# A change to a kernel

A Trainium2 kernel in raw Bass for eight cores. Each change is traced through the code before it is run; then its result is given, and at the end why.

## The inputs

The reference program's inputs, by name, type and shape, before any split over the cores:

~~~text
L0_attn_hidden_states: float32 [2, 4096, 2048]
L0_attn_Wq: float32 [2048, 2048]
L0_attn_Wk: float32 [2048, 512]
L0_attn_Wv: float32 [2048, 512]
L0_attn_Wo: float32 [2048, 2048]
L0_ffn_gate_w: int32 [8192, 2048]
L0_ffn_gate_scale: float32 [8192]
L0_ffn_up_w: int32 [8192, 2048]
L0_ffn_up_scale: float32 [8192]
L0_ffn_down_w: int32 [2048, 8192]
L0_ffn_down_scale: float32 [2048]
~~~

## The kernel

This version passes the check below. Parts that the changes do not touch are left out, as marked.

~~~python
import contextlib
import numpy as np
import ml_dtypes
import concourse.bass as bass
import concourse.mybir as mybir
from concourse.bass_utils import run_bass_kernel_spmd
F32 = mybir.dt.float32
BF16 = mybir.dt.bfloat16
F16 = mybir.dt.float16
I32 = mybir.dt.int32
U16 = mybir.dt.uint16
AF = mybir.ActivationFunctionType
ALU = mybir.AluOpType
AX = mybir.AxisListType
B, S, D = 2, 4096, 2048
HQ, HKV, HD = 16, 4, 128
NCORES = 8
T = 1024
HALO = 512
TK = T + HALO
KC = D // 128
IC = 8192 // 128
NQT = T // 128
EPS = 1e-5
BIG = 1.0e30
HALF = 32
NP = IC // 2
HP = NP // 2
FIN = 12
NIT = HQ * NQT
NPR = 8
LAG = 13
PLAG = 11
NQU = 28
SB0 = 16512
KB = 1024
def build_nc():
    nc = bass.Bass("TRN2", target_bir_lowering=False)
    x_own = nc.dram_tensor("x_own", [KC, 128, T], F32, kind="ExternalInput")
    x_halo = nc.dram_tensor("x_halo", [128, KC * HALO], F32, kind="ExternalInput")
    x_res = nc.dram_tensor("x_res", [NQT, 128, D], F32, kind="ExternalInput")
    masks = nc.dram_tensor("masks", [128, 512], BF16, kind="ExternalInput")
    later = nc.dram_tensor("later", [128, 128], U16, kind="ExternalInput")
    parts = nc.dram_tensor("parts", [128, 1024], BF16, kind="ExternalInput")
    wq_os = nc.dram_tensor("wq_os", [HQ, 128, 2048], F32, kind="ExternalInput")
    wk_os = nc.dram_tensor("wk_os", [HKV, 128, 2048], F32, kind="ExternalInput")
    wv_ks = nc.dram_tensor("wv_ks", [KC, 128, 512], F32, kind="ExternalInput")
    wo_bs = nc.dram_tensor("wo_bs", [4, 128, HQ * 512], F32, kind="ExternalInput")
    wg_is = nc.dram_tensor("wg_is", [IC, 128, 2048], I32, kind="ExternalInput")
    wu_is = nc.dram_tensor("wu_is", [IC, 128, 2048], I32, kind="ExternalInput")
    wd_bs = nc.dram_tensor("wd_bs", [4, 16, 128, 2048], I32, kind="ExternalInput")
    gu_scl = nc.dram_tensor("gu_scl", [128, 128], F32, kind="ExternalInput")
    d_scl = nc.dram_tensor("d_scl", [128, D], F32, kind="ExternalInput")
    ident = nc.dram_tensor("ident", [128, 128], BF16, kind="ExternalInput")
    y1s = nc.dram_tensor("y1s", [NQT, 128, D], F32)
    y_out = nc.dram_tensor("y", [NQT, 128, D], F32, kind="ExternalOutput")
    def at(name, cols, dt, off):
        return nc.alloc_sbuf_tensor_at(name, [128, cols], dt, offset=SB0 + off)
# ... lines 59 to 80 left out
    yA, yC = at("yA", KC * 512, F16, 80 * KB), at("yC", KC * 512, F16, 96 * KB)
    yT3, yT2, yT4 = [at(n, 8 * 512, F16, o * KB) for n, o in (("yT3", 32), ("yT2", 48), ("yT4", 40))]
    y1b = [at(f"y1b{i}", D, F16, (112, 116, 40, 44)[i % 4] * KB) for i in range(8)]
    raw_off = [136, 140, 144, 148, 160, 164, 112, 116]
    raw = [at(f"raw{i}", 2048, F16, raw_off[i] * KB) for i in range(8)]
    cmb_off = [152, 154, 168, 170, 156, 158] + [172 + 2 * i for i in range(6)]
    cmb = [at(f"cmb{i}", 1024, F16, cmb_off[i] * KB) for i in range(12)]
    ra, rb, rc, rd = [[at(f"{n}_{m}", 512, F32, (o + 2 * m) * KB) for m in range(2)]
# ... lines 89 to 114 left out
    def hcols(c, a, n):
        return ht[c // 4][:, T * (c % 4) + a:T * (c % 4) + a + n]
    with contextlib.ExitStack() as ctx:
        ps = [ctx.enter_context(nc.psum_tensor(f"ps{i}", [128, 1024], F32)) for i in range(4)]
        def bank(b):
            return ps[b // 2][:, 512 * (b % 2):512 * (b % 2) + 512]
        def sem(name):
            return ctx.enter_context(nc.semaphore(name))
# ... lines 123 to 131 left out
        ld_gu = [sem(f"ld_gu{i}") for i in range(8)]
# ... lines 133 to 140 left out
        pe_wo, pe_m, pe_wd, pe_dt, pe_f = (sem("pe_wo"), sem("pe_m"), sem("pe_wd"), sem("pe_dt"), sem("pe_f"))
# ... lines 142 to 145 left out
        ve_wo, ve_bn, ve_ag, ve_eps, ve_rs, ve_nm, ve_y7 = (sem("ve_wo"), sem("ve_bn"), sem("ve_ag"), sem("ve_eps"),
                                                            sem("ve_rs"), sem("ve_nm"), sem("ve_y7"))
        ve_t3, ve_t2, ve_t4, ve_t1, ve_cw, ve_s = (sem("ve_t3"), sem("ve_t2"), sem("ve_t4"), sem("ve_t1"),
                                                   sem("ve_cw"), sem("ve_s"))
        ve_b, ve_u2, ve_u3, ve_c21, ve_u4, ve_c22, ve_c12 = (sem("ve_b"), sem("ve_u2"), sem("ve_u3"), sem("ve_c21"),
                                                             sem("ve_u4"), sem("ve_c22"), sem("ve_c12"))
        ve_h, ve_cd, ve_dx, ve_da, ve_cf = sem("ve_h"), sem("ve_cd"), sem("ve_dx"), sem("ve_da"), sem("ve_cf")
        ac_p, ac_exp, ac_q, ac_sd, ac_y1, ac_cw, ac_a, ac_sil, ac_yn = (
            sem("ac_p"), sem("ac_exp"), sem("ac_q"), sem("ac_sd"), sem("ac_y1"), sem("ac_cw"), sem("ac_a"),
            sem("ac_sil"), sem("ac_yn"))
# ... lines 156 to 159 left out
        def qunit(u):
            if u < 4:
                return u, 1
            return 4 + (u - 4) // 8 * 4 + u % 4, (u - 4) // 4 % 2
        Q2, Q3, Q1, Q4 = 0, 2, 4, 6
        def rslot(p, m, r):
            return 4 * (p % 2) + 2 * r + m
        def cslot(p, q, m):
            return (8 * p + q + m) % 12
        def cfree(e, p, k):
            c = 8 * p + k
            if c >= 12:
                q, kk = (c - 12) // 8, (c - 12) % 8
                e.wait_ge(pe_m, 14 * q + (4, 5, 6, 7, 10, 11, 12, 13)[kk] + 1)
            elif k in (2, 3) or c >= 6:
                e.wait_ge(pe_wo, 32)
        def wpos(b, j):
            if (b, j) == (0, 7):
                return 9
            if b == 1 and j < 2:
                return 7 + j
            return 8 * b + j
# ... lines 182 to 184 left out
        WA = 32
        NW = len(slabs)
        @block.tensor
        def _(t):
            def free(b, r):
                if r == 2 or r == 3:
                    t.wait_ge(ve_p, 8 * (r - 1) + b + 1)
                elif b % 2 == 0:
                    t.wait_ge(ve_p, (0, 4, 0, 0, 24)[r] + b // 2 + 1)
                else:
                    t.wait_ge(ac_p, (0, 4, 0, 0, 8)[r] + b // 2 + 1)
            for q in range(2):
                for k in range(8 * q, 8 * q + 8):
                    t.wait_ge(ld_xv[k], 32)
                    for j in range(8):
# ... lines 200 to 203 left out
                        if k == 8 * q + 7:
                            mm.then_inc(pe_p, 1)
                for g in range(HKV):
                    t.wait_ge(ld_wk[q][min(g, 2)], 16 if g < 2 else 32)
# ... lines 208 to 236 left out
            def values(m):
                g, qt = m // 8, m % 8
                t.wait_ge(ve_part, 2 * m + 2)
                if m >= 1:
                    t.wait_ge(ac_pv, m)
                for b in range(5):
                    vo = 512 * (qt + b) + 128 * g
                    mm = t.matmul(bank(6), vT[:, vo:vo + 128],
                                  pT[m % 3][:, 512 * b:512 * b + 512], start=(b == 0), stop=(b == 4))
                mm.then_inc(pe_pv, 1)
            def wo_tile(b, j):
                if j == 0 or (b, j) == (1, 2):
                    t.wait_ge(ld_wo[b % 2], (64, 128, 128)[b - 1])
                if b > 1:
                    t.wait_ge(ve_wo, wpos(b - 1, j) + 1)
                elif j < 4 or j == 7:
                    t.wait_ge(ac_exp, NIT)
                elif j < 6:
                    t.wait_ge(ve_wo, wpos(0, j + 2) + 1)
                else:
                    t.wait_ge(ac_pv, NIT // 4)
                for h in range(HQ):
                    mm = t.matmul(bank(j), attn[:, T * h + 128 * j:T * h + 128 * j + 128],
                                  wo[b % 2][:, 512 * h:512 * h + 512], start=(h == 0), stop=(h == HQ - 1))
                mm.then_inc(pe_wo, 1)
            t.wait_ge(ld_msk, 64)
            for n in range(NIT + 16):
                if n < NIT:
# ... lines 265 to 284 left out
                    if qt < 4:
                        mm = t.matmul(far, idn[:, :], msk[:, 0:128], start=False, stop=True)
                    mm.then_inc(pe_sc, 1)
                if n == NIT + 12:
                    wo_tile(1, 0)
                    wo_tile(1, 1)
                    values(NIT // 4 - 1)
                if n < 4 * NQU:
# ... lines 293 to 302 left out
                    if n % 4 == 3:
                        mm.then_inc(pe_q, 1)
                else:
                    j, part = (n - 4 * NQU) // 4, n % 4
                    if part == 0:
# ... lines 308 to 310 left out
                        else:
                            t.wait_ge(ve_wo, j - 1)
                    if part == 3:
                        t.wait_ge(ac_pv, 25 + j)
                    for h in range(4 * part, 4 * part + 4):
                        mm = t.matmul(bank(4 + j % 2), attn[:, T * h + 128 * j:T * h + 128 * j + 128],
                                      wo[0][:, 512 * h:512 * h + 512], start=(h == 0), stop=(h == HQ - 1))
                    if part == 3:
                        mm.then_inc(pe_wo, 1)
                if n >= LAG and n % 4 == LAG % 4 and n - LAG < NIT - 4:
                    values((n - LAG) // 4)
            for b in range(1, 4):
                for j in range(2 if b == 1 else 0, NQT):
                    wo_tile(b, j)
            def empty(p, x):
                if p % HP == 0 and x < 8:
                    if p == 0:
                        t.wait_ge(ve_wo, 24 + x + 1)
                    else:
                        t.wait_ge(ve_dx, 24 + x + 1)
                    return
                q, y = (14 * p + x - 8) // 14, (14 * p + x - 8) % 14
                reader = (ac_a, ve_b, ve_u2, ve_u3, ve_c21, ve_c22, ve_c12)[y // 2]
                t.wait_ge(reader, 2 * q + y % 2 + 1)
            def product(p, x, w, y):
                for k in range(8):
                    mm = t.matmul(bank((14 * p + x) % 8), w[:, 128 * k:128 * k + 128],
                                  y[:, 512 * k:512 * k + 512], start=(k == 0), stop=(k == 7))
                mm.then_inc(pe_m, 1)
            def pair(p):
                for m in range(2):
                    t.wait_ge(ac_cw, 2 * p + m + 1)
                    empty(p, m)
                    if p == 0 and m == 0:
                        for j in range(4):
                            t.wait_ge(ld_tr[j], 16)
                    product(p, m, raw[rslot(p, m, 0)][:, 0:1024], yA[:, 0:4096])
                for m in range(2):
                    empty(p, 2 + m)
                    product(p, 2 + m, raw[rslot(p, m, 0)][:, 1024:2048], yA[:, 4096:8192])
                for m in range(2):
                    t.wait_ge(ve_s, 8 * p + 2 + m + 1)
                    empty(p, 4 + m)
                    if p == 0 and m == 0:
                        t.wait_ge(ve_t2, 4)
                    product(p, 4 + m, cmb[cslot(p, Q2, m)], yT2)
                for m in range(2):
                    t.wait_ge(ve_s, 8 * p + 4 + m + 1)
                    empty(p, 6 + m)
                    if p == 0 and m == 0:
                        t.wait_ge(ve_t3, 4)
                    product(p, 6 + m, cmb[cslot(p, Q3, m)], yT3)
                for m in range(2):
                    t.wait_ge(ve_cw, 2 * p + m + 1)
                    empty(p, 8 + m)
                    if p == 0 and m == 0:
                        t.wait_ge(ve_t4, 1)
                    product(p, 8 + m, raw[rslot(p, m, 1)][:, 1024:2048], yT4)
                for m in range(2):
                    t.wait_ge(ve_s, 8 * p + m + 1)
                    empty(p, 10 + m)
                    if p == 0 and m == 0:
                        t.wait_ge(ve_t1, 1)
                    product(p, 10 + m, cmb[cslot(p, Q1, m)], yC[:, 0:4096])
                for m in range(2):
                    t.wait_ge(ve_s, 8 * p + 6 + m + 1)
                    empty(p, 12 + m)
                    if p == 0 and m == 0:
                        for j in range(4, NQT):
                            t.wait_ge(ld_tr[j], 16 if j < NQT - 1 else 32)
                    product(p, 12 + m, cmb[cslot(p, Q4, m)], yC[:, 4096:8192])
            def down(lo, hi, q):
                for d in range(lo, hi):
                    _, b, ss = stages[d]
                    for n, s in enumerate(ss):
                        w = first_slab[d] + n
                        t.wait_ge(ve_cd, w + 1)
                        if d == lo:
                            t.wait_ge(ve_h, 4 * (q - HP) + 4 + 8 * (s - 8 * lo // 4) + 8)
                        for j in range(8):
                            if n == 0:
                                if d > lo:
                                    t.wait_ge(ve_dx, 8 * (d - 1) + j + 1)
                                elif j < 2:
                                    t.wait_ge(ve_u3, 2 * q + j + 1)
                                elif j < 4:
                                    t.wait_ge(ve_c21, 2 * q + j - 1)
                                elif j < 6:
                                    t.wait_ge(ve_c22, 2 * q + j - 3)
                                else:
                                    t.wait_ge(ve_c12, 2 * q + j - 5)
                            for c in range(4):
                                mm = t.matmul(bank(j), hcols((4 * s + c) % HALF, 128 * j, 128),
                                              wd[w % 4][:, 512 * c:512 * c + 512],
                                              start=(n == 0 and c == 0), stop=(n == len(ss) - 1 and c == 3))
                            if n == len(ss) - 1:
                                mm.then_inc(pe_dt, 1)
                            if n < len(ss) - 1 and j == 7:
                                mm.then_inc(pe_wd, 1)
            for p in range(HP):
                pair(p)
            down(0, 4, HP - 1)
            for p in range(HP, NP):
                pair(p)
            down(4, 8, NP - 1)
            for j in range(NQT):
                for b in range(4):
                    for s in range(3):
                        if j == 0:
                            t.wait_ge(ve_cf, 3 * b + s + 1)
                        if s == 0:
                            if j < 2:
                                t.wait_ge(ve_dx, 56 + 4 * j + b + 1)
                            else:
                                t.wait_ge(ve_fx, 4 * (j - 2) + b + 1)
# ... lines 426 to 431 left out
                    if (j, b) == (NQT - 1, 3):
                        t.wait_ge(ve_fx, 25)
                        for q in range(2):
                            for c in range(FIN):
                                w = wdf[9 + c // 4][:, 512 * (c % 4) + 256 * q:512 * (c % 4) + 256 * q + 256]
                                mm = t.matmul(bank(7 - 7 * q)[:, 0:256],
                                              hcols(20 + c, 128 * j, 128), w, start=(c == 0), stop=(c == FIN - 1))
                            mm.then_inc(pe_f, 1)
                    else:
                        mm.then_inc(pe_f, 1)
        def slab_read(e, w):
            d, _, _ = slabs[w]
            if w == first_slab[d] + len(stages[d][2]) - 1:
                e.wait_ge(pe_dt, 8 * d + 8)
            else:
                e.wait_ge(pe_wd, w + 1 - d)
        @block.vector
        def _(v):
            def cen2(p, m):
                r = rslot(p, m, 1)
                v.wait_ge(ld_gu[r], 16 * (p // 2 + 1))
                v.tensor_scalar(raw[r][:, :], raw[r][:, :], -128.0, None, ALU.add).then_inc(ve_cw, 1)
            def quarter(p, m, i, k):
                return raw[rslot(p, m, i - 1)][:, 1024 * (k - 1):1024 * k]
            def sum1(p, m):
                v.wait_ge(ve_cw, 2 * p + m + 1)
                cfree(v, p, Q1 + m)
                if p > 0:
                    v.wait_ge(ve_s, 8 * p)
                v.tensor_tensor(cmb[cslot(p, Q1, m)][:, :], quarter(p, m, 2, 1), quarter(p, m, 2, 2),
                                ALU.add).then_inc(ve_s, 1)
            def sum2(p, m):
                v.wait_ge(ac_cw, 2 * p + m + 1)
                v.wait_ge(ve_s, 8 * p + m + 1)
                cfree(v, p, Q2 + m)
                v.tensor_tensor(cmb[cslot(p, Q2, m)][:, :], cmb[cslot(p, Q1, m)][:, :], quarter(p, m, 1, 1),
                                ALU.subtract).then_inc(ve_s, 1)
            def sum3(p, m):
                cfree(v, p, Q3 + m)
                v.tensor_tensor(cmb[cslot(p, Q3, m)][:, :], quarter(p, m, 1, 1), quarter(p, m, 2, 1),
                                ALU.subtract).then_inc(ve_s, 1)
            def sum4(p, m):
                v.wait_ge(ve_s, 8 * p + 2 + m + 1)
                cfree(v, p, Q4 + m)
                v.tensor_tensor(cmb[cslot(p, Q4, m)][:, :], quarter(p, m, 1, 2), cmb[cslot(p, Q2, m)][:, :],
                                ALU.subtract).then_inc(ve_s, 1)
            def cen_wd(w):
                v.wait_ge(ld_wd[w % 4], 16 * (w // 4 + 1))
                v.tensor_scalar(wd[w % 4][:, :], wd[w % 4][:, :], -128.0, None, ALU.add).then_inc(ve_cd, 1)
            def cen_wf(n):
                v.wait_ge(ld_wf[n // 6], 96)
                v.tensor_scalar(wdf[n][:, :], wdf[n][:, :], -128.0, None, ALU.add).then_inc(ve_cf, 1)
            for j in range(0, 8, 2):
                v.wait_ge(pe_p, j + 1)
# ... lines 486 to 515 left out
            def add_wo(b, j):
                if b == 0:
                    v.wait_ge(ld_xr0[j], 16)
                else:
                    v.wait_ge(ld_xr[b - 1][j // 4], 64)
                v.wait_ge(pe_wo, wpos(b, j) + 1)
                sl = Sx[j][:, 512 * b:512 * b + 512]
                v.tensor_tensor(sl, sl, bank(j if b > 0 else 4 + j % 2), ALU.add).then_inc(ve_wo, 1)
            def far_keys(m):
                for r in range(4):
                    v.wait_ge(ld_pt[4 * (m % 2) + r], 16 * (m // 2 + 1))
                if m >= 3:
                    v.wait_ge(pe_pv, m - 2)
                v.tensor_tensor(pT[m % 3][:, 0:512], pT[m % 3][:, 2048:2560], prt[:, 512:1024],
                                ALU.mult).then_inc(ve_part, 1)
            def own_keys(m):
                v.wait_ge(ve_part, 2 * m + 1)
                v.tensor_tensor(pT[m % 3][:, 2048:2560], pT[m % 3][:, 2048:2560], prt[:, 0:512],
                                ALU.mult).then_inc(ve_part, 1)
# ... lines 535 to 572 left out
            for n in range(NQT):
                v.wait_ge(ld_xr[2][n // 4], 64)
                v.wait_ge(pe_wo, 24 + n + 1)
                sl = Sx[n][:, 1536:2048]
                v.tensor_tensor(sl, sl, bank(n), ALU.add).then_inc(ve_wo, 1)
                v.wait_ge(ve_wo, 24 + n + 1)
                v.bn_stats(bst[n][:, 18:24], sl).then_inc(ve_bn, 1)
                v.wait_ge(ve_bn, 24 + n + 1)
# ... lines 581 to 588 left out
            v.tensor_scalar(y1b[NQT - 1][:, 1024:2048], Sx[NQT - 1][:, 1024:2048], rs1[NQT - 1][:, :], nm1[NQT - 1][:, :],
                            ALU.mult, ALU.add).then_inc(ve_y7, 1)
            def tok(buf, j):
                return buf.rearrange("p (k q) -> p k q", k=8)[:, :, 128 * j:128 * j + 128]
            yB11, yB21 = yA[:, 0:4096], yA[:, 4096:8192]
            yB12, yB22 = yC[:, 0:4096], yC[:, 4096:8192]
            def t3_t2(j):
                v.wait_ge(ld_tr[4 + j], 16 if j < 3 else 32)
                v.tensor_tensor(tok(yT3[:, :], j), tok(yB22, j), tok(yB12, j), ALU.subtract).then_inc(ve_t3, 1)
                v.wait_ge(ve_t3, j + 1)
                if j == 0:
                    for i in range(4):
                        v.wait_ge(ld_tr[i], 16)
                v.tensor_tensor(tok(yT2[:, :], j), tok(yT3[:, :], j), tok(yB11, j), ALU.add).then_inc(ve_t2, 1)
            def c11(p, m):
                v.wait_ge(pe_m, 14 * p + 2 + m + 1)
                v.wait_ge(ac_a, 2 * p + m + 1)
                if p > 0:
                    if m == 0:
                        v.wait_ge(ac_sil, 4 * p - 3)
                    else:
                        v.wait_ge(ve_h, 4 * p - 3)
                if p == HP:
                    v.wait_ge(st_yb[0], 256)
                v.tensor_tensor(rb[m][:, :], ra[m][:, :], bank((14 * p + 2 + m) % 8), ALU.add).then_inc(ve_b, 1)
            def u2(p, m):
                v.wait_ge(pe_m, 14 * p + 4 + m + 1)
                v.wait_ge(ve_b, 2 * p + m + 1)
                v.tensor_tensor(ra[m][:, :], ra[m][:, :], bank((14 * p + 4 + m) % 8), ALU.add).then_inc(ve_u2, 1)
            def u3(p, m):
                v.wait_ge(pe_m, 14 * p + 6 + m + 1)
                v.wait_ge(ve_u2, 2 * p + m + 1)
                if p > 0:
                    if m == 0:
                        v.wait_ge(ac_sil, 4 * p - 1)
                    else:
                        v.wait_ge(ve_h, 4 * p - 1)
                if p == HP:
                    v.wait_ge(st_yb[1], 256)
                v.tensor_tensor(rc[m][:, :], ra[m][:, :], bank((14 * p + 6 + m) % 8), ALU.add).then_inc(ve_u3, 1)
            def c21(p, m):
                v.wait_ge(pe_m, 14 * p + 8 + m + 1)
                v.wait_ge(ve_u3, 2 * p + m + 1)
                if p > 0:
                    if m == 0:
                        v.wait_ge(ac_sil, 4 * p - 2)
                    else:
                        v.wait_ge(ve_h, 4 * p - 2)
                v.tensor_tensor(rd[m][:, :], rc[m][:, :], bank((14 * p + 8 + m) % 8),
                                ALU.subtract).then_inc(ve_c21, 1)
            def u4_c22(p, m):
                v.wait_ge(pe_m, 14 * p + 10 + m + 1)
                v.wait_ge(ve_u3, 2 * p + m + 1)
                v.tensor_tensor(ra[m][:, :], ra[m][:, :], bank((14 * p + 10 + m) % 8), ALU.add).then_inc(ve_u4, 1)
                v.wait_ge(ve_c21, 2 * p + m + 1)
                v.tensor_tensor(rc[m][:, :], rc[m][:, :], bank((14 * p + 10 + m) % 8), ALU.add).then_inc(ve_c22, 1)
            def c12(p, m):
                v.wait_ge(pe_m, 14 * p + 12 + m + 1)
                v.wait_ge(ve_u4, 2 * p + m + 1)
                v.tensor_tensor(ra[m][:, :], ra[m][:, :], bank((14 * p + 12 + m) % 8), ALU.add).then_inc(ve_c12, 1)
            def hprod(p, x):
                i, tt = ((2 * p, 0), (2 * p + 1, 0), (2 * p + 1, 1), (2 * p, 1))[x]
                v.wait_ge(ac_sil, 4 * p + x + 1)
                if x == 0:
                    v.wait_ge(ve_b, 2 * p + 2)
                elif x == 1:
                    v.wait_ge(ve_c21, 2 * p + 2)
                elif x == 2:
                    v.wait_ge(ve_c22, 2 * p + 2)
                else:
                    v.wait_ge(ve_c12, 2 * p + 2)
                src = (rb, rd, rc, ra)[x][1][:, :]
                if x == 0 and p in (0, 2, 4):
                    v.wait_ge(st_sp[p // 4], (64, 80, 96)[p // 2])
                v.scalar_tensor_tensor(hcols(i % HALF, 512 * tt, 512), src, gus[:, 64 + i:65 + i],
                                       sil[x % 2][:, :], ALU.mult, ALU.mult).then_inc(ve_h, 1)
# ... lines 665 to 704 left out
            def first_pair():
# ... lines 706 to 715 left out
                c11(0, 1)
                v.wait_ge(ve_t3, 4)
                v.tensor_tensor(yB12, yB12, yB11, ALU.subtract).then_inc(ve_t1, 1)
                sum4(0, 0)
                sum4(0, 1)
                v.wait_ge(ld_scl, 16)
                hprod(0, 0)
                for m in range(2):
                    u2(0, m)
                for m in range(2):
                    u3(0, m)
                for m in range(2):
# ... lines 728 to 745 left out
            def evac(d, j, b):
                v.wait_ge(pe_dt, 8 * d + j + 1)
                if 8 * d + j >= 2:
                    v.wait_ge(ve_da, 8 * d + j - 1)
                v.tensor_tensor(tmp[j % 2][:, :], bank(j), dsc[:, 512 * b:512 * b + 512],
                                ALU.mult).then_inc(ve_dx, 1)
            def accum(d, j, b):
                v.wait_ge(ve_dx, 8 * d + j + 1)
                if d < 4:
                    v.wait_ge(ac_yn, 8 * d + j + 1)
                    sl = ybk[j][:, :]
                else:
                    v.wait_ge(ld_sy[b], 128)
                    sl = Sy[j][:, 512 * b:512 * b + 512]
                v.tensor_tensor(sl, sl, tmp[j % 2][:, :], ALU.add).then_inc(ve_da, 1)
            def down(lo, hi):
                end = first_slab[hi - 1] + len(stages[hi - 1][2])
                nxt = first_slab[lo] + 2
                for d in range(lo, hi):
                    _, b, ss = stages[d]
                    last = first_slab[d] + len(ss) - 1
                    while nxt <= min(last + 1, end - 1):
                        cen_wd(nxt)
                        nxt += 1
                    if d == lo:
                        v.wait_ge(ve_h, 4 * HP if lo == 0 else 4 * NP)
                        v.wait_ge(ld_dsc, 16)
                    evac(d, 0, b)
                    for j in range(1, 8):
                        evac(d, j, b)
                        accum(d, j - 1, b)
                        if j == 4 and nxt < end:
                            cen_wd(nxt)
                            nxt += 1
                    accum(d, 7, b)
                    if d in (4, 6):
                        for n in range(3 * d - 12, 3 * d - 6):
                            cen_wf(n)
# ... lines 784 to 790 left out
            NF = 4 * NQT
            def stats(n):
                j, b = n // 4, n % 4
                v.wait_ge(po_fa, n + 1)
                dst = bsl if j == NQT - 1 else bst[j]
                v.bn_stats(dst[:, 6 * b:6 * b + 6], Sy[j][:, 512 * b:512 * b + 512]).then_inc(ve_fb, 1)
            def norm(j):
                v.wait_ge(ve_fb, 4 * j + 4 if j < NQT - 1 else 4 * j + 5)
                v.bn_aggr(mv[j][:, :], bst[j][:, :] if j < NQT - 1 else bsl[:, :]).then_inc(ve_fg, 1)
                v.wait_ge(ac_fs, j + 1)
                v.reciprocal(rs[j][:, :], sd[j][:, :]).then_inc(ve_fr, 1)
                v.wait_ge(ve_fr, j + 1)
                v.scalar_tensor_tensor(nm[j][:, :], mv[j][:, 0:1], -1.0, rs[j][:, :], ALU.mult,
                                       ALU.mult).then_inc(ve_fn, 1)
# ... lines 805 to 837 left out
        def _(s):
# ... lines 839 to 844 left out
            for j in (1, 3):
                s.wait_ge(pe_p, 32 + j + 1)
                s.copy(vT[:, 512 * j:512 * j + 512], bank(j)).then_inc(ac_p, 1)
            for g in (1, 3):
                s.wait_ge(pe_p, 36 + g + 1)
                s.copy(kT[:, TK * g:TK * g + HALO], bank(4 + g)).then_inc(ac_p, 1)
            for hh in (1, 3):
                s.wait_ge(pe_p, 40 + hh + 1)
                s.activation(qT[0][:, T * hh:T * hh + 512], bank(hh), AF.Copy, bias=0.0,
                             scale=-1.0 / HD).then_inc(ac_p, 1)
            def attn_out(m):
                g, qt = m // 8, m % 8
                s.wait_ge(pe_pv, m + 1)
                out = attn[:, T * 4 * g:T * 4 * g + 4 * T].rearrange("p (h q) -> p h q", h=4)
                s.copy(out[:, :, 128 * qt:128 * qt + 128],
                       bank(6).rearrange("p (h q) -> p h q", h=4)).then_inc(ac_pv, 1)
# ... lines 861 to 877 left out
            def spill(j):
                s.dma_start(y1s[j, :, :], Sx[j][:, :]).then_inc(st_sp[min(j // 2, 1)], 16)
            def cen1(p, m):
                r = rslot(p, m, 0)
                s.wait_ge(ld_gu[r], 16 * (p // 2 + 1))
                s.activation(raw[r][:, :], raw[r][:, :], AF.Copy, bias=-128.0, scale=1.0).then_inc(ac_cw, 1)
            def spill_block(j, b):
                s.dma_start(y1s[j, :, 512 * b:512 * b + 512], Sx[j][:, 512 * b:512 * b + 512]).then_inc(st_sp[0], 16)
            for b in range(3):
                s.wait_ge(ve_wo, wpos(b, 0) + 1)
                spill_block(0, b)
            cen1(0, 0)
            cen1(0, 1)
            s.wait_ge(ve_eps, 1)
            for n in range(NQT):
                s.wait_ge(ve_ag, n + 1)
                s.activation(sd[n][:, :], mv[n][:, 1:2], AF.Sqrt, bias=eps[:, :]).then_inc(ac_sd, 1)
# ... lines 895 to 901 left out
                             scale=rs1[n][:, :]).then_inc(ac_y1, 1)
            s.wait_ge(ld_scl, 16)
            def copy_a(p, m):
                s.wait_ge(pe_m, 14 * p + m + 1)
                if p > 0:
                    if m == 0:
                        s.wait_ge(ac_sil, 4 * p)
                    else:
                        s.wait_ge(ve_h, 4 * p)
                if p == HP:
                    s.wait_ge(st_yb[0], 256)
                s.copy(ra[m][:, :], bank((14 * p + m) % 8)).then_inc(ac_a, 1)
            def sil_of(p, x):
                i = 2 * p + (0, 1, 1, 0)[x]
                s.wait_ge((ve_b, ve_c21, ve_c22, ve_c12)[x], 2 * p + 1)
                src = (rb, rd, rc, ra)[x][0][:, :]
                if 4 * p + x >= 2:
                    s.wait_ge(ve_h, 4 * p + x - 1)
                if p == HP and x == 0:
                    s.wait_ge(ve_da, 32)
                s.activation(sil[x % 2][:, :], src, AF.Silu, bias=0.0, scale=gus[:, i:i + 1]).then_inc(ac_sil, 1)
            def spair(p):
                copy_a(p, 0)
# ... lines 925 to 934 left out
                    spill(2 * p)
                    spill(2 * p + 1)
                sil_of(p, 1)
                if p == 0:
                    cen1(1, 0)
                    cen1(1, 1)
                sil_of(p, 2)
                sil_of(p, 3)
            for p in range(HP):
# ... lines 944 to 962 left out
        def _(g):
# ... lines 964 to 979 left out
            def xr(b, j):
                g.dma_start(Sx[j][:, 512 * b:512 * b + 512],
                            x_res[j, :, 512 * b:512 * b + 512]).then_inc(ld_xr0[j] if b == 0 else ld_xr[b - 1][j // 4], 16)
# ... lines 983 to 1006 left out
                    xr(b, j)
            def gu(p, x):
                src = wg_is if x % 2 == 0 else wu_is
                r = 4 * (p % 2) + x
                g.dma_start(raw[r][:, :], src[2 * p + x // 2, :, :]).then_inc(ld_gu[r], 16)
            g.wait_ge(pe_pv, 32)
            for i in range(8):
                g.wait_ge(ld_pt[i], 256)
            for b in range(2, 4):
# ... lines 1016 to 1019 left out
                if b == 3:
                    gu(0, 2)
                    gu(0, 3)
                if b == 2:
                    gu(0, 0)
                    gu(0, 1)
            g.wait_ge(pe_wo, 32)
            for j in range(NQT):
                g.wait_ge(ld_tr[j], 16 if j < NQT - 1 else 32)
            for x in range(4):
                gu(1, x)
            def first_free(p):
                g.wait_ge(pe_m, 14 * p + 4)
                g.wait_ge(ve_s, 8 * p + 8)
            def second_free(p):
                g.wait_ge(pe_m, 14 * p + 10)
            def wds(w):
                if w >= 4:
                    slab_read(g, w - 4)
                _, b, sl = slabs[w]
                g.dma_start(wd[w % 4][:, :], wd_bs[b, sl, :, :]).then_inc(ld_wd[w % 4], 16)
# ... lines 1041 to 1063 left out
            def wfs(n):
                g.dma_start(wdf[n][:, :], wd_bs[n // 3, 13 + n % 3, :, :]).then_inc(ld_wf[n // 6], 16)
# ... lines 1066 to 1084 left out
            for n in range(4 * NQT - 1):
                j, b = n // 4, n % 4
                sl = Sy[j][:, 512 * b:512 * b + 512]
                g.wait_ge(ve_fx, n + 1)
                g.tensor_tensor(sl, sl, tmf[n % 4][:, :], ALU.add).then_inc(po_fa, 1)
        @block.sync
        def _(sy):
            sy.wait_ge(ld_xv[KC - 1], 32)
            sy.dma_start(msk[:, :], masks[:, :]).then_inc(ld_msk, 16)
            sy.dma_start(idn[:, :], ident[:, :]).then_inc(ld_msk, 16)
            sy.dma_start(ltr[:, :], later[:, :]).then_inc(ld_msk, 16)
            sy.dma_start(prt[:, :], parts[:, :]).then_inc(ld_msk, 16)
            for n in range(NIT):
                m = n // 4
                sy.wait_ge(po_nm, n + 1)
                if m >= 3:
                    sy.wait_ge(pe_pv, m - 2)
                out = pT[m % 3][:, :].rearrange("p (b h q) -> p b h q", b=5, h=4)
                sy.dma_start_transpose(out[:, 1:5, n % 4, :], prb[n % NPR][:, :]).then_inc(ld_pt[n % 8], 16)
            sy.wait_ge(pe_pv, 32)
            for i in range(8):
                sy.wait_ge(ld_pt[i], 256)
            sy.dma_start(gus[:, :], gu_scl[:, :]).then_inc(ld_scl, 16)
            for j in range(NQT - 1):
                dst = (yA if j < 4 else yC)[:, :].rearrange("p (k q) -> p k q", k=KC)
                sy.wait_ge(ac_y1, j + 1)
                sy.dma_start_transpose(dst[:, :, 128 * (j % 4):128 * (j % 4) + 128], y1b[j][:, :]).then_inc(ld_tr[j], 16)
            dst = yC[:, :].rearrange("p (k q) -> p k q", k=KC)
            sy.wait_ge(ve_y7, 1)
            sy.dma_start_transpose(dst[:, 8:16, 384:512], y1b[NQT - 1][:, 1024:2048]).then_inc(ld_tr[NQT - 1], 16)
            sy.wait_ge(ac_y1, NQT)
            sy.dma_start_transpose(dst[:, 0:8, 384:512], y1b[NQT - 1][:, 0:1024]).then_inc(ld_tr[NQT - 1], 16)
            sy.dma_start(dsc[:, :], d_scl[:, :]).then_inc(ld_dsc, 16)
            for j in range(2):
                sy.wait_ge(st_sp[j], (80, 96)[j])
            sy.wait_ge(pe_m, 14 * HP)
            sy.wait_ge(ac_sil, 4 * HP)
            sy.wait_ge(ve_h, 4 * HP)
            for d in range(4):
                for j in range(NQT):
                    if d > 0:
                        sy.wait_ge(st_yb[j // 4], 64 * d)
                    sy.dma_start(ybk[j][:, :], y1s[j, :, 512 * d:512 * d + 512]).then_inc(ld_yb, 16)
                for j in range(NQT):
                    sy.wait_ge(ve_da, 8 * d + j + 1)
                    sy.dma_start(y1s[j, :, 512 * d:512 * d + 512], ybk[j][:, :]).then_inc(st_yb[j // 4], 16)
            for j in range(2):
                sy.wait_ge(st_yb[j], 256)
            sy.wait_ge(pe_m, 14 * NP)
            sy.wait_ge(ac_sil, 4 * NP)
            sy.wait_ge(ve_h, 4 * NP)
            for b in range(4):
                for j in range(NQT):
                    sy.dma_start(Sy[j][:, 512 * b:512 * b + 512],
                                 y1s[j, :, 512 * b:512 * b + 512]).then_inc(ld_sy[b], 16)
            for j in range(NQT - 1):
                for q in range(2):
                    sy.wait_ge(ac_y2, 2 * j + q + 1)
                    sy.dma_start(y_out[j, :, 1024 * q:1024 * q + 1024],
                                 Sy[j][:, 1024 * q:1024 * q + 1024]).then_inc(st_y, 16)
            for q in range(3):
                sy.wait_ge(ve_y2, q + 1)
                sy.dma_start(y_out[NQT - 1, :, 512 * q:512 * q + 512],
                             Sy[NQT - 1][:, 512 * q:512 * q + 512]).then_inc(st_y, 16)
            sy.wait_ge(st_y, 16 * (2 * NQT + 2))
    return nc
def _prep_shared(inp):
# ... lines 1152 to 1161 left out
    def oslab(W, oc):
        return np.ascontiguousarray(W.reshape(KC, 128, oc, 128).transpose(2, 1, 0, 3).reshape(oc, 128, KC * 128))
    def islab(W):
        return np.ascontiguousarray(W.reshape(IC, 128, KC, 128).transpose(0, 3, 2, 1).reshape(IC, 128, KC * 128))
# ... lines 1166 to 1172 left out
    parts = np.tile(np.stack([later.T == 0, later.T == 1])[:, :, None, :], (1, 1, 4, 1))
# ... lines 1174 to 1177 left out
def _mk_masks(part):
    return np.full((128, 512), BIG if part == 0 else 0.0, np.float32).astype(ml_dtypes.bfloat16)
def _prep_core(x, c):
    b, part = c // 4, c % 4
    tok0 = T * part
    xb = np.asarray(x)[b]
    x_res = np.ascontiguousarray(xb[tok0:tok0 + T].reshape(NQT, 128, D))
    x_own = np.ascontiguousarray(xb[tok0:tok0 + T].T.reshape(KC, 128, T))
    halo = np.zeros((HALO, D), np.float32)
    if part:
        halo[:] = xb[tok0 - HALO:tok0]
    x_halo = np.ascontiguousarray(halo.T.reshape(KC, 128, HALO).transpose(1, 0, 2).reshape(128, KC * HALO))
    return dict(x_own=x_own, x_res=x_res, x_halo=x_halo, masks=_mk_masks(part))
# ... lines 1191 to 1206 left out
~~~

## The check

Each version is built for the chip and then run in the instruction-level simulator with its race detector on. The run must end, and the outputs must be finite and agree with the reference within bounds. A version can fail by a data race, a semaphore race, a deadlock, NaN or inf, wrong values, a read of memory that it has not written, or a refusal by the build. The simulator fills memory that was never written with NaN and refuses most reads of bytes that still belong to an earlier tile.

## Change 1, to the kernel above

~~~diff
--- before.py
+++ after.py
@@ -81,8 +81,8 @@
     yA, yC = at("yA", KC * 512, F16, 80 * KB), at("yC", KC * 512, F16, 96 * KB)
     yT3, yT2, yT4 = [at(n, 8 * 512, F16, o * KB) for n, o in (("yT3", 32), ("yT2", 48), ("yT4", 40))]
     y1b = [at(f"y1b{i}", D, F16, (112, 116, 40, 44)[i % 4] * KB) for i in range(8)]
-    raw_off = [136, 140, 144, 148, 160, 164, 112, 116]
-    raw = [at(f"raw{i}", 2048, F16, raw_off[i] * KB) for i in range(8)]
+    raw_off = [136, 140, 144, 148, 160, 164, 112, 116, 192.5, 196.5]
+    raw = [at(f"raw{i}", 2048, F16, int(raw_off[i] * KB)) for i in range(10)]
     cmb_off = [152, 154, 168, 170, 156, 158] + [172 + 2 * i for i in range(6)]
     cmb = [at(f"cmb{i}", 1024, F16, cmb_off[i] * KB) for i in range(12)]
     ra, rb, rc, rd = [[at(f"{n}_{m}", 512, F32, (o + 2 * m) * KB) for m in range(2)]
@@ -163,14 +163,28 @@
             return 4 + (u - 4) // 8 * 4 + u % 4, (u - 4) // 4 % 2
         Q2, Q3, Q1, Q4 = 0, 2, 4, 6
         def rslot(p, m, r):
+            if p == 1 and r == 0:
+                return 8 + m
             return 4 * (p % 2) + 2 * r + m
+        def mcount(p, x):
+            if p == 0 and x >= 4:
+                return x + 5
+            if p == 1 and x < 4:
+                return x + 5
+            return 14 * p + x + 1
+        def mbank(p, x):
+            if p == 0 and x >= 4:
+                return bank(x % 4)
+            if p == 1 and x < 4:
+                return bank(4 + x)
+            return bank((14 * p + x) % 8)
         def cslot(p, q, m):
             return (8 * p + q + m) % 12
         def cfree(e, p, k):
             c = 8 * p + k
             if c >= 12:
                 q, kk = (c - 12) // 8, (c - 12) % 8
-                e.wait_ge(pe_m, 14 * q + (4, 5, 6, 7, 10, 11, 12, 13)[kk] + 1)
+                e.wait_ge(pe_m, mcount(q, (4, 5, 6, 7, 10, 11, 12, 13)[kk]))
             elif k in (2, 3) or c >= 6:
                 e.wait_ge(pe_wo, 32)
         def wpos(b, j):
@@ -285,6 +299,8 @@
                     if qt < 4:
                         mm = t.matmul(far, idn[:, :], msk[:, 0:128], start=False, stop=True)
                     mm.then_inc(pe_sc, 1)
+                if n >= LAG and n % 4 == LAG % 4 and n - LAG < NIT - 4:
+                    values((n - LAG) // 4)
                 if n == NIT + 12:
                     wo_tile(1, 0)
                     wo_tile(1, 1)
@@ -317,27 +333,34 @@
                                       wo[0][:, 512 * h:512 * h + 512], start=(h == 0), stop=(h == HQ - 1))
                     if part == 3:
                         mm.then_inc(pe_wo, 1)
-                if n >= LAG and n % 4 == LAG % 4 and n - LAG < NIT - 4:
-                    values((n - LAG) // 4)
             for b in range(1, 4):
                 for j in range(2 if b == 1 else 0, NQT):
                     wo_tile(b, j)
             def empty(p, x):
-                if p % HP == 0 and x < 8:
-                    if p == 0:
-                        t.wait_ge(ve_wo, 24 + x + 1)
-                    else:
-                        t.wait_ge(ve_dx, 24 + x + 1)
+                if p == 0 and x < 4 or p == 1 and x < 4:
+                    t.wait_ge(ve_wo, 24 + 4 * p + x + 1)
+                    return
+                if p == HP and x < 8:
+                    t.wait_ge(ve_dx, 24 + x + 1)
+                    return
+                if p == 0:
+                    t.wait_ge((ac_a, ve_b, ve_u2, ve_u3, ve_c21)[x // 2 - 2], x % 2 + 1)
+                    return
+                if p == 1 and 6 <= x < 10:
+                    t.wait_ge((ac_a, ve_b)[x // 2 - 3], 2 + x % 2 + 1)
+                    return
+                if p == 1 and 10 <= x < 12:
+                    t.wait_ge(ve_c12, x % 2 + 1)
                     return
                 q, y = (14 * p + x - 8) // 14, (14 * p + x - 8) % 14
                 reader = (ac_a, ve_b, ve_u2, ve_u3, ve_c21, ve_c22, ve_c12)[y // 2]
                 t.wait_ge(reader, 2 * q + y % 2 + 1)
             def product(p, x, w, y):
                 for k in range(8):
-                    mm = t.matmul(bank((14 * p + x) % 8), w[:, 128 * k:128 * k + 128],
+                    mm = t.matmul(mbank(p, x), w[:, 128 * k:128 * k + 128],
                                   y[:, 512 * k:512 * k + 512], start=(k == 0), stop=(k == 7))
                 mm.then_inc(pe_m, 1)
-            def pair(p):
+            def pair_own(p):
                 for m in range(2):
                     t.wait_ge(ac_cw, 2 * p + m + 1)
                     empty(p, m)
@@ -348,6 +371,7 @@
                 for m in range(2):
                     empty(p, 2 + m)
                     product(p, 2 + m, raw[rslot(p, m, 0)][:, 1024:2048], yA[:, 4096:8192])
+            def pair_rest(p):
                 for m in range(2):
                     t.wait_ge(ve_s, 8 * p + 2 + m + 1)
                     empty(p, 4 + m)
@@ -407,11 +431,17 @@
                                 mm.then_inc(pe_dt, 1)
                             if n < len(ss) - 1 and j == 7:
                                 mm.then_inc(pe_wd, 1)
-            for p in range(HP):
-                pair(p)
+            pair_own(0)
+            pair_own(1)
+            pair_rest(0)
+            pair_rest(1)
+            for p in range(2, HP):
+                pair_own(p)
+                pair_rest(p)
             down(0, 4, HP - 1)
             for p in range(HP, NP):
-                pair(p)
+                pair_own(p)
+                pair_rest(p)
             down(4, 8, NP - 1)
             for j in range(NQT):
                 for b in range(4):
@@ -449,7 +479,7 @@
         def _(v):
             def cen2(p, m):
                 r = rslot(p, m, 1)
-                v.wait_ge(ld_gu[r], 16 * (p // 2 + 1))
+                v.wait_ge(ld_gu[r % 8 + r // 8 * 4], 16 * (p // 2 + 1))
                 v.tensor_scalar(raw[r][:, :], raw[r][:, :], -128.0, None, ALU.add).then_inc(ve_cw, 1)
             def quarter(p, m, i, k):
                 return raw[rslot(p, m, i - 1)][:, 1024 * (k - 1):1024 * k]
@@ -601,7 +631,7 @@
                         v.wait_ge(ld_tr[i], 16)
                 v.tensor_tensor(tok(yT2[:, :], j), tok(yT3[:, :], j), tok(yB11, j), ALU.add).then_inc(ve_t2, 1)
             def c11(p, m):
-                v.wait_ge(pe_m, 14 * p + 2 + m + 1)
+                v.wait_ge(pe_m, mcount(p, 2 + m))
                 v.wait_ge(ac_a, 2 * p + m + 1)
                 if p > 0:
                     if m == 0:
@@ -610,13 +640,13 @@
                         v.wait_ge(ve_h, 4 * p - 3)
                 if p == HP:
                     v.wait_ge(st_yb[0], 256)
-                v.tensor_tensor(rb[m][:, :], ra[m][:, :], bank((14 * p + 2 + m) % 8), ALU.add).then_inc(ve_b, 1)
+                v.tensor_tensor(rb[m][:, :], ra[m][:, :], mbank(p, 2 + m), ALU.add).then_inc(ve_b, 1)
             def u2(p, m):
-                v.wait_ge(pe_m, 14 * p + 4 + m + 1)
+                v.wait_ge(pe_m, mcount(p, 4 + m))
                 v.wait_ge(ve_b, 2 * p + m + 1)
-                v.tensor_tensor(ra[m][:, :], ra[m][:, :], bank((14 * p + 4 + m) % 8), ALU.add).then_inc(ve_u2, 1)
+                v.tensor_tensor(ra[m][:, :], ra[m][:, :], mbank(p, 4 + m), ALU.add).then_inc(ve_u2, 1)
             def u3(p, m):
-                v.wait_ge(pe_m, 14 * p + 6 + m + 1)
+                v.wait_ge(pe_m, mcount(p, 6 + m))
                 v.wait_ge(ve_u2, 2 * p + m + 1)
                 if p > 0:
                     if m == 0:
@@ -625,27 +655,27 @@
                         v.wait_ge(ve_h, 4 * p - 1)
                 if p == HP:
                     v.wait_ge(st_yb[1], 256)
-                v.tensor_tensor(rc[m][:, :], ra[m][:, :], bank((14 * p + 6 + m) % 8), ALU.add).then_inc(ve_u3, 1)
+                v.tensor_tensor(rc[m][:, :], ra[m][:, :], mbank(p, 6 + m), ALU.add).then_inc(ve_u3, 1)
             def c21(p, m):
-                v.wait_ge(pe_m, 14 * p + 8 + m + 1)
+                v.wait_ge(pe_m, mcount(p, 8 + m))
                 v.wait_ge(ve_u3, 2 * p + m + 1)
                 if p > 0:
                     if m == 0:
                         v.wait_ge(ac_sil, 4 * p - 2)
                     else:
                         v.wait_ge(ve_h, 4 * p - 2)
-                v.tensor_tensor(rd[m][:, :], rc[m][:, :], bank((14 * p + 8 + m) % 8),
+                v.tensor_tensor(rd[m][:, :], rc[m][:, :], mbank(p, 8 + m),
                                 ALU.subtract).then_inc(ve_c21, 1)
             def u4_c22(p, m):
-                v.wait_ge(pe_m, 14 * p + 10 + m + 1)
+                v.wait_ge(pe_m, mcount(p, 10 + m))
                 v.wait_ge(ve_u3, 2 * p + m + 1)
-                v.tensor_tensor(ra[m][:, :], ra[m][:, :], bank((14 * p + 10 + m) % 8), ALU.add).then_inc(ve_u4, 1)
+                v.tensor_tensor(ra[m][:, :], ra[m][:, :], mbank(p, 10 + m), ALU.add).then_inc(ve_u4, 1)
                 v.wait_ge(ve_c21, 2 * p + m + 1)
-                v.tensor_tensor(rc[m][:, :], rc[m][:, :], bank((14 * p + 10 + m) % 8), ALU.add).then_inc(ve_c22, 1)
+                v.tensor_tensor(rc[m][:, :], rc[m][:, :], mbank(p, 10 + m), ALU.add).then_inc(ve_c22, 1)
             def c12(p, m):
-                v.wait_ge(pe_m, 14 * p + 12 + m + 1)
+                v.wait_ge(pe_m, mcount(p, 12 + m))
                 v.wait_ge(ve_u4, 2 * p + m + 1)
-                v.tensor_tensor(ra[m][:, :], ra[m][:, :], bank((14 * p + 12 + m) % 8), ALU.add).then_inc(ve_c12, 1)
+                v.tensor_tensor(ra[m][:, :], ra[m][:, :], mbank(p, 12 + m), ALU.add).then_inc(ve_c12, 1)
             def hprod(p, x):
                 i, tt = ((2 * p, 0), (2 * p + 1, 0), (2 * p + 1, 1), (2 * p, 1))[x]
                 v.wait_ge(ac_sil, 4 * p + x + 1)
@@ -716,12 +746,12 @@
                 c11(0, 1)
                 v.wait_ge(ve_t3, 4)
                 v.tensor_tensor(yB12, yB12, yB11, ALU.subtract).then_inc(ve_t1, 1)
+                for m in range(2):
+                    u2(0, m)
                 sum4(0, 0)
                 sum4(0, 1)
                 v.wait_ge(ld_scl, 16)
                 hprod(0, 0)
-                for m in range(2):
-                    u2(0, m)
                 for m in range(2):
                     u3(0, m)
                 for m in range(2):
@@ -879,7 +909,7 @@
                 s.dma_start(y1s[j, :, :], Sx[j][:, :]).then_inc(st_sp[min(j // 2, 1)], 16)
             def cen1(p, m):
                 r = rslot(p, m, 0)
-                s.wait_ge(ld_gu[r], 16 * (p // 2 + 1))
+                s.wait_ge(ld_gu[r % 8 + r // 8 * 4], 16 * (p // 2 + 1))
                 s.activation(raw[r][:, :], raw[r][:, :], AF.Copy, bias=-128.0, scale=1.0).then_inc(ac_cw, 1)
             def spill_block(j, b):
                 s.dma_start(y1s[j, :, 512 * b:512 * b + 512], Sx[j][:, 512 * b:512 * b + 512]).then_inc(st_sp[0], 16)
@@ -888,6 +918,8 @@
                 spill_block(0, b)
             cen1(0, 0)
             cen1(0, 1)
+            cen1(1, 0)
+            cen1(1, 1)
             s.wait_ge(ve_eps, 1)
             for n in range(NQT):
                 s.wait_ge(ve_ag, n + 1)
@@ -902,7 +934,7 @@
                              scale=rs1[n][:, :]).then_inc(ac_y1, 1)
             s.wait_ge(ld_scl, 16)
             def copy_a(p, m):
-                s.wait_ge(pe_m, 14 * p + m + 1)
+                s.wait_ge(pe_m, mcount(p, m))
                 if p > 0:
                     if m == 0:
                         s.wait_ge(ac_sil, 4 * p)
@@ -910,7 +942,7 @@
                         s.wait_ge(ve_h, 4 * p)
                 if p == HP:
                     s.wait_ge(st_yb[0], 256)
-                s.copy(ra[m][:, :], bank((14 * p + m) % 8)).then_inc(ac_a, 1)
+                s.copy(ra[m][:, :], mbank(p, m)).then_inc(ac_a, 1)
             def sil_of(p, x):
                 i = 2 * p + (0, 1, 1, 0)[x]
                 s.wait_ge((ve_b, ve_c21, ve_c22, ve_c12)[x], 2 * p + 1)
@@ -935,9 +967,6 @@
                     spill(2 * p)
                     spill(2 * p + 1)
                 sil_of(p, 1)
-                if p == 0:
-                    cen1(1, 0)
-                    cen1(1, 1)
                 sil_of(p, 2)
                 sil_of(p, 3)
             for p in range(HP):
@@ -1007,8 +1036,8 @@
                     xr(b, j)
             def gu(p, x):
                 src = wg_is if x % 2 == 0 else wu_is
-                r = 4 * (p % 2) + x
-                g.dma_start(raw[r][:, :], src[2 * p + x // 2, :, :]).then_inc(ld_gu[r], 16)
+                r = rslot(p, x % 2, x // 2)
+                g.dma_start(raw[r][:, :], src[2 * p + x // 2, :, :]).then_inc(ld_gu[r % 8 + r // 8 * 4], 16)
             g.wait_ge(pe_pv, 32)
             for i in range(8):
                 g.wait_ge(ld_pt[i], 256)
@@ -1020,19 +1049,21 @@
                 if b == 3:
                     gu(0, 2)
                     gu(0, 3)
+                    gu(1, 0)
+                    gu(1, 1)
                 if b == 2:
                     gu(0, 0)
                     gu(0, 1)
             g.wait_ge(pe_wo, 32)
             for j in range(NQT):
                 g.wait_ge(ld_tr[j], 16 if j < NQT - 1 else 32)
-            for x in range(4):
+            for x in range(2, 4):
                 gu(1, x)
             def first_free(p):
-                g.wait_ge(pe_m, 14 * p + 4)
+                g.wait_ge(pe_m, mcount(p, 3))
                 g.wait_ge(ve_s, 8 * p + 8)
             def second_free(p):
-                g.wait_ge(pe_m, 14 * p + 10)
+                g.wait_ge(pe_m, mcount(p, 9))
             def wds(w):
                 if w >= 4:
                     slab_read(g, w - 4)
@@ -1114,6 +1145,8 @@
             sy.dma_start_transpose(dst[:, 8:16, 384:512], y1b[NQT - 1][:, 1024:2048]).then_inc(ld_tr[NQT - 1], 16)
             sy.wait_ge(ac_y1, NQT)
             sy.dma_start_transpose(dst[:, 0:8, 384:512], y1b[NQT - 1][:, 0:1024]).then_inc(ld_tr[NQT - 1], 16)
+            sy.wait_ge(pe_m, mcount(1, 3))
+            sy.wait_ge(ve_s, 16)
             sy.dma_start(dsc[:, :], d_scl[:, :]).then_inc(ld_dsc, 16)
             for j in range(2):
                 sy.wait_ge(st_sp[j], (80, 96)[j])
~~~

### Trace

1. Hunks in order.
- `raw_off`: raw[8], raw[9] added at 192.5 and 196.5 KB.
- `rslot`, `mcount`, `mbank`, `cfree`: slots, pe_m targets and PSUM banks of pairs 0 and 1.
- `values` call moves ahead of the wo_tile and q/wo part of an iteration; bank 6, pe_pv.
- `empty`, `product`, `pair_own`/`pair_rest`: new PE order and bank waits.
- `cen2`, `cen1`, `gu`: ld_gu index `r % 8 + r // 8 * 4`.
- c11 to c12 and copy_a: mcount and mbank.
- first_pair: u2(0) ahead of sum4(0).
- ACT: cen1(1,*) moves before the Sqrt loop.
- gpsimd: gu(1,0), gu(1,1) in the b == 3 step; first_free and second_free by mcount.
- sync: two waits before the dsc load.

2. pe_m numbering. PE issues own(0), own(1), rest(0), rest(1): x=0..3 of pair 0 are counts 1..4; pair 1 x=0..3 are 5..8; pair 0 x=4..13 are 9..18; pair 1 x=4..13 are 19..28. mcount gives x+1, x+5, x+5 and 14+x+1 = 19..28. All agree. Pair 2 starts at 29 = 14*2+0+1. The Trainium skill says matmuls complete in program order, so a count identifies its product.

3. Banks. own(0): 0..3. own(1): 4..7. rest(0), `bank(x % 4)`: x=4..7 give 0..3, x=8..11 give 0..3, x=12,13 give 0,1. rest(1), (14+x)%8: 2,3,4,5,6,7,0,1,2,3. Pair 2 x=0 gives 4. Every reader in c11..c12 and copy_a takes mbank with the same x, so no reader looks at another bank.

4. Does each reuse wait for the last reader?
- Pair 0 x=0..3 wait ve_wo 25..28, pair 1 x=0..3 wait 29..32; the tail loop reads `bank(n)` and reaches 24+n+1, so bank 4 is released at 29. Right.
- Pair 0 x=4,5 on 0,1: ac_a 1,2 (copy_a(0)). x=6,7 on 2,3: ve_b. x=8,9: ve_u2 for x=4,5. x=10,11: ve_u3 for x=6,7. x=12,13: ve_c21 for x=8,9.
- Pair 1 x=4,5 on 2,3: general rule, 14+4-8=10, so q=0, y=10: ve_c22 1,2, the second reader of pair 0 x=10,11 after u4. Right.
- x=6,7 on 4,5: ac_a 3,4. x=8,9 on 6,7: ve_b 3,4. x=10,11 on 0,1: ve_c12 1,2, for pair 0 x=12,13. x=12,13 on 2,3: 18 gives q=1, y=4, ve_u2 3,4.
- Pair 2 x=0 on bank 4: 20 gives y=6, ve_u3 3, the reader of (1,6). Pair 2 x=4 on bank 0: y=10, ve_c22 for (1,10). A middle pair such as 8 and the p == HP branch keep the plain rule.
No bank is rewritten before its reader's increment.

5. Does the new PE order deadlock? own(1) needs ac_cw 3,4, ve_wo 32, and yA, already waited for in own(0). rest(0) needs ac_a 1,2, ve_b, sums and yT tiles of pair 0, none needing copy_a(1). copy_a(1,0) waits ac_sil 4, which needs ve_c12 1, from rest(0) x=12. rest(1) x=4,5 needs ve_c22 1,2, then x=6 needs ac_a 3; both come after rest(0). c11(1) follows copy_a(1) and gates only x=8. sum1(1,0) waits cfree: c=12, q=0, mcount(0,4)=9, gated by pair 0 work. No ring appears in the printed lines.

6. first_pair: u2(0,m) waits pe_m 9,10. Those products need sum2, ve_t2 4 and ac_a, plus own(1). yT2 tiles precede if t3_t2 precedes c11(0,1); part of first_pair is left out, but the following `v.wait_ge(ve_t3, 4)` shows those writes were issued already. sum4 and hprod(0,0) do not feed x=4,5. u2 overwrites ra after `v.wait_ge(ve_b, ...)`, so c11 has read it. The move closes.

7. Moved values. It fires at n%4==1, n=13..133. Between old and new place lies the body for n%4==1; pe_q increments at n%4==3 and pe_wo at part 3, so no increment crosses it. The wait `ac_pv, 25 + j` at n=115+4j has values up to at least m=24+j issued, as needed. At n=140 the n%4 is 0, so values(31) is not disturbed. At n=13, m=0 needs items 0..3, whose scores were issued long before. Bank 6 is not used by `bank(4 + j % 2)`. Part of the q code is left out, but the operations keep their order within themselves.

8. ld_gu. r=8,9 map to 4,5; r=0..7 map to themselves. gu(1,0) raises ld_gu[4] to 16, cen1(1,0) waits 16*(1//2+1)=16. gu(3,0) writes raw[4], raising the same semaphore to 32, which cen1(3,0) awaits. Can the two increments mix? gu(3,0) would follow first_free(1), pe_m 8 and ve_s 16; pe_m 8 lies behind ac_cw 4, behind cen1(1) seeing 16. The caller lines are left out, but that helper is the only printed release.

9. Slot releases. first_free(0): pe_m 4 and ve_s 8 cover raw[0], raw[1]. second_free(0): mcount(0,9)=14 is the second x=8,9 product, reading raw[2], raw[3]. first_free(1)=8 is earlier than the old 18, but pair 1 half 0 lives in raw[8], raw[9]; raw[4], raw[5] have no earlier gate/up reader. second_free(1)=24 covers raw[6], raw[7]. cfree's kk table maps cmb to x=4,5,6,7,10..13, matching product.

10. ACT and gpsimd. Does cen1(1) before the Sqrt loop block the normalisation for ever? It needs gu(1,0), gu(1,1), issued in the b == 3 step, before gpsimd waits pe_wo 32 or ld_tr. wo_tile(3) needs no ACT output beyond ac_exp and ac_pv. cen1(1) only needs the loads, so ACT goes on. ac_cw keeps its order 1,2,3,4. The removed block inside spair carried no wait of its own beyond cen1's.

11. Memory at 192.5..200.5 KB. End in bytes: 16512 + 205312 = 221824, under 229376. Who else is there? The allocation lines are left out. dsc is 2048 F32 = 8 KB, the same size as the two slots, and the diff adds waits just before its load, which points to sharing with dsc. `sy.wait_ge(pe_m, mcount(1, 3))` = 8 covers PE reads of raw[8], raw[9]; `ve_s, 16` covers sums 2, 3, 4 of pair 1 reading quarter 1. All sync transposes were issued earlier, so the wait withholds nothing pair 1 needs, and evac waits ld_dsc much later.

12. Who held those bytes before? gu(1,0) follows pe_pv 32 and all ld_pt at 256, so attention probabilities and their transposes are finished; gus is loaded by sync after just these waits. A buffer read until pe_wo 32, such as a wo half, would be unsafe, and the printed lines do not place it. The cmb waits on pe_wo 32 concern 168 to 184 KB. This stays the open risk.

13. Operand checks. gu casts I32 to F16 from GpSimd, where the Trainium skill's DMA page allows casts. The offset is even, fitting F16. Vector operands keep their kinds.

14. Weighing. Counts, banks, releases and order agree for pairs 0, 1, 2 and HP. The riskiest access is the early load of raw[8], raw[9], closed on the later side by the pe_m 8 and ve_s 16 waits and on the earlier side by pe_pv 32 and ld_pt only for attention buffers. A data race there is the main alternative; the forecast is a pass.

Verdict before the run: it passes the check (chance of passing: 73 in 100).

### Result

The version passed the check. It also gave the right result on a Trainium2 chip.

## Why change 1 passed

A near version failed with a data race:

~~~text
PsumBankConflict: PSUM bank conflict (core 0): PE WRITE(ps0) and the earlier DVE READ(ps0) both use PSUM bank 0, partitions 0-31, and nothing orders them: the earlier instruction is DVE instruction #1117 and engine PE is only synchronized with DVE instructions through #1116.
Prior Instruction I-12378 : DVE TensorTensor out=[dt.float32@tmp0_278_set:[[512, 128], [1, 512]]] in=[dt.float32@ps0_set:[[1024, 128], [1, 512]], dt.float32@dsc_188_set+1536:[[2048, 128], [1, 512]]] op=AluOpType.mult  update:S[ve_dx]++1
[cut]
~~~

From that version to this one:

~~~diff
--- before.py
+++ after.py
@@ -341,4 +341,7 @@
                     t.wait_ge(ve_wo, 24 + 4 * p + x + 1)
                     return
+                if p == HP and x < 8:
+                    t.wait_ge(ve_dx, 24 + x + 1)
+                    return
                 if p == 0:
                     t.wait_ge((ac_a, ve_b, ve_u2, ve_u3, ve_c21)[x // 2 - 2], x % 2 + 1)
@@ -346,4 +349,7 @@
                 if p == 1 and 6 <= x < 10:
                     t.wait_ge((ac_a, ve_b)[x // 2 - 3], 2 + x % 2 + 1)
+                    return
+                if p == 1 and 10 <= x < 12:
+                    t.wait_ge(ve_c12, x % 2 + 1)
                     return
                 q, y = (14 * p + x - 8) // 14, (14 * p + x - 8) % 14
~~~

The rewritten `empty` could most easily break where pair HP reuses banks just after `down(0, 4, HP - 1)`. Pair 16 starts at 14 * 16 = 224, so x=0 goes to bank 0 and x=0..7 cover all eight banks. Their last readers are the `evac` calls of d=3, not the pair arithmetic. The kept branch `if p == HP and x < 8: t.wait_ge(ve_dx, 24 + x + 1)` waits for 25 to 32, and `evac(3, j, b)` raises `ve_dx` to 24 + j + 1.

The near version lacks that branch. There x=0 falls to the plain rule: (224 - 8) // 14 = 15, y = 6, so `ve_u3` at 31, a read made before `down` refilled the bank. The message fits: its DVE instruction is a multiply of ps0 by dsc+1536, updating `ve_dx`, so `evac` with j=0, b=3. The PE write is named only as a write of ps0, bank 0. After the `evac` of d=3, j=0 the next PE write of bank 0 is x=0 of pair 16. Every other `evac` of bank 0 is followed by a printed PE wait for its count: `8 * (d - 1) + j + 1` inside `down`, and 57 before the final loop.

The rule comes from the PSUM skill page: a TensorE write and a VectorE read of one bank and quadrant must be ordered. The near version on a chip: not run. The other added branch, `ve_c12` for (1, 10) and (1, 11), is not tied to the message: x=6,7 already wait for `ac_a` 3 and 4, behind `ac_sil` 4 and `ve_h` 4, hence `ve_c12` 1 and 2.

The trace in hindsight. The forecast was right. Step 4 decided it with correct bank and semaphore counts for pairs 0, 1 and 2, but it never traced pair HP, the place where the near version failed.

Step 4 is false: "the p == HP branch keep the plain rule". For x<8 it waits for `ve_dx` 25 to 32; the plain rule gives `ve_u3` 31 at x=0.

Step 5 is false: "gates only x=8". `c11(1, 1)` also gates x=9, through `ve_b` 4.

Step 12's doubt, who held 192.5 to 200.5 KB before, is settled for the simulator: no race was reported. Steps 6, 7, 8, 11 and 12 rested partly on left-out lines, and sharing with `dsc` was a guess.

To carry over. When a change rewrites PSUM bank reuse waits case by case, check the first products after an intervening phase that used the same banks: they must be ordered after that phase's last reader, not only after the previous pair's.
